# A change to a kernel

A Trainium2 kernel in Tile for eight cores. Each change is traced through the code before it is run; then its result is given, and at the end why.

## The inputs

From the reference program:

~~~python
kernel_name = 'mk_seq_preln_d1_jaxref_r4_bbffd6'
~~~

The reference program's inputs, by name, type and shape, before any split over the cores:

~~~text
L0_attn_hidden_states: bfloat16 [16, 1024, 256]
L0_attn_in_proj_w: bfloat16 [1024, 256]
L0_attn_conv_w: bfloat16 [512, 1, 4]
L0_attn_conv_b: bfloat16 [512]
L0_attn_x_proj_w: bfloat16 [192, 128]
L0_attn_dt_proj_w: bfloat16 [512, 16]
L0_attn_dt_proj_b: bfloat16 [512]
L0_attn_A_log: bfloat16 [512, 16]
L0_attn_Dskip: bfloat16 [512]
L0_attn_out_proj_w: bfloat16 [256, 512]
L0_ffn_w_gate: bfloat16 [704, 256]
L0_ffn_w_up: bfloat16 [704, 256]
L0_ffn_w_down: bfloat16 [256, 704]
~~~

## The kernel

This version passes the check below. Lines that stand in the diff are not repeated here, as marked.

~~~python
import concourse.bass as bass
import concourse.tile as tile
from concourse import mybir
ACT = mybir.ActivationFunctionType
ALU = mybir.AluOpType
AX = mybir.AxisListType
F32 = mybir.dt.float32
BF = mybir.dt.bfloat16
I16 = mybir.dt.int16
I32 = mybir.dt.int32
T = 512
NT = T // 128
NJ = T // 32
NC = 4
H, N, D, DM, FI = 4, 16, 128, 256, 704
EPS = 1e-5
GROUPS = [list(range(8))]
ALL8 = ("core_a", "core_b", "hbm")
def input_shard_spec():
    return {
        "L0_attn_hidden_states": (ALL8, None, None),
        "L0_ffn_w_gate": (ALL8, None),
        "L0_ffn_w_up": (ALL8, None),
        "L0_ffn_w_down": (ALL8, None),
    }
def kernel(tc, ins, outs):
    nc = tc.nc
    V, G, S, PE = nc.vector, nc.gpsimd, nc.scalar, nc.tensor
    hs = ins["L0_attn_hidden_states"]
    out = outs[0]
    with (
        tc.sbuf_pool(name="const", bufs=1) as cp,
        tc.sbuf_pool(name="wload", bufs=1) as wl,
# ... lines 34 to 51 stand in the diff
            return pmm.tile([128, 1024], BF, name="mm", tag="mm")
        def copy(dst, src):
            S.activation(dst, src, ACT.Copy)
        def load_x(c):
            b, q = divmod(c, 2)
            x = big.tile([128, NT, DM], BF, name="x", tag="x", bufs=3)
            nc.sync.dma_start(out=x[:], in_=hs[b, q * T:(q + 1) * T, :].rearrange("(a p) k -> p a k", p=128))
            return x
        x0 = load_x(0)
        win = sp.tile([128, 8, DM], BF, name="win", tag="s4", bufs=3)
        wsrc = ins["L0_attn_in_proj_w"][:, :].rearrange("(a p) k -> p a k", p=128)
        nc.sync.dma_start(out=win[:, 0:4], in_=wsrc[:, 0:4])
        cw = cp.tile([128, H, 4], BF, name="cw")
        nc.scalar.dma_start(out=cw[:], in_=ins["L0_attn_conv_w"][:, :, :].rearrange("(h p) o k -> p h (o k)", p=128))
        xw = cp.tile([96, 2, 128], BF, name="xw")
        nc.scalar.dma_start(out=xw[:], in_=ins["L0_attn_x_proj_w"][:, :].rearrange("(a p) k -> p a k", p=96))
        dtw = cp.tile([128, H, 16], BF, name="dtw")
        nc.scalar.dma_start(out=dtw[:], in_=ins["L0_attn_dt_proj_w"][:, :].rearrange("(h p) k -> p h k", p=128))
        alog = cp.tile([128, H, N], BF, name="alog")
        nc.scalar.dma_start(out=alog[:], in_=ins["L0_attn_A_log"][:, :].rearrange("(h p) k -> p h k", p=128))
        cb = cp.tile([128, H], BF, name="cb")
        dtb = cp.tile([128, H], BF, name="dtb")
        dsk = cp.tile([128, H], BF, name="dsk")
        with nc.allow_non_contiguous_dma(reason="small per-channel vectors"):
            nc.scalar.dma_start(out=cb[:], in_=ins["L0_attn_conv_b"][:].rearrange("(h p) -> p h", p=128))
            nc.scalar.dma_start(out=dtb[:], in_=ins["L0_attn_dt_proj_b"][:].rearrange("(h p) -> p h", p=128))
            nc.scalar.dma_start(out=dsk[:], in_=ins["L0_attn_Dskip"][:].rearrange("(h p) -> p h", p=128))
        nc.sync.dma_start(out=win[:, 4:8], in_=wsrc[:, 4:8])
        wo = sp.tile([128, 2, 1024], BF, name="wo", tag="cc", bufs=2)
        nc.sync.dma_start(out=wo[:, :, 0:512], in_=ins["L0_attn_out_proj_w"][:, :].rearrange("(a p) k -> p a k", p=128))
        wgu = wl.tile([88, 2, DM], BF, name="wgu")
        nc.sync.dma_start(out=wgu[:, 0, :], in_=ins["L0_ffn_w_gate"][:, :])
        nc.sync.dma_start(out=wgu[:, 1, :], in_=ins["L0_ffn_w_up"][:, :])
        wdn = wl.tile([128, 176], BF, name="wdn")
        nc.sync.dma_start(out=wdn[:], in_=ins["L0_ffn_w_down"][:, :].rearrange("m (s f) -> (m s) f", s=4))
        ident = cp.tile([128, 128], BF, name="ident")
        G.memset(ident[:], 0.0)
        G.affine_select(out=ident[:], in_=ident[:], compare_op=ALU.not_equal, fill=1.0,
# ... lines 90 to 102 stand in the diff
            inv = wl.tile([128, 16], F32, name="qinv")
            V.tensor_reduce(sc[0:p, 0:nb], x3, AX.X, ALU.max, apply_absolute_value=True)
            V.tensor_scalar(sc[0:p, 0:nb], sc[0:p, 0:nb], 1.0 / 6.0, 1e-12, ALU.mult, ALU.max)
            V.reciprocal(inv[0:p, 0:nb], sc[0:p, 0:nb])
            V.tensor_scalar(inv[0:p, 0:nb], inv[0:p, 0:nb], 1.0 - 2.0 ** -22, None, ALU.mult)
            v = wl.tile([128, 256], F32, name="qv")
            m = wl.tile([128, 256], F32, name="qm")
            vv, mm = v[0:p, 0:nb * 16], m[0:p, 0:nb * 16]
            v3 = vv.rearrange("p (b i) -> p b i", i=16)
            V.tensor_tensor(v3, x3, inv[0:p, 0:nb].unsqueeze(2).to_broadcast([p, nb, 16]), ALU.mult)
            V.tensor_scalar(mm.bitcast(I32), vv.bitcast(I32), 0x7F800000, None, ALU.bitwise_and)
            V.tensor_scalar(mm, mm, 1.0, 6291456.0, ALU.max, ALU.mult)
            V.tensor_tensor(vv, vv, mm, ALU.add)
            V.tensor_tensor(vv, vv, mm, ALU.subtract)
            if half:
                V.tensor_scalar(sc[0:p, 0:nb], sc[0:p, 0:nb], 0.5, None, ALU.mult)
            V.tensor_tensor(dst.rearrange("p (b i) -> p b i", i=16), v3,
                            sc[0:p, 0:nb].unsqueeze(2).to_broadcast([p, nb, 16]), ALU.mult)
        def quant_a(dst, src, nb, last):
            x3 = src.rearrange("p (b i) -> p b i", i=16)
            x4 = src.rearrange("p (b r j) -> p b r j", r=8, j=2)
            sc = wk.tile([128, 64], F32, name="asc", bufs=3)
            inv = wk.tile([128, 64], F32, name="ainv", bufs=3)
            sc2 = wk.tile([128, 64, 2], BF, name="asc2", bufs=3)
            inv2 = wk.tile([128, 64, 2], BF, name="ainv2", bufs=3)
            V.tensor_reduce(sc[:, 0:nb], x3, AX.X, ALU.max, apply_absolute_value=True)
            yield
            V.tensor_scalar(sc[:, 0:nb], sc[:, 0:nb], 1.0 / 6.0, 1e-12, ALU.mult, ALU.max)
            yield
            V.reciprocal(inv[:, 0:nb], sc[:, 0:nb])
            copy(sc2[:, 0:nb, :], sc[:, 0:nb].unsqueeze(2).to_broadcast([128, nb, 2]))
            yield
            V.tensor_copy(inv2[:, 0:nb, :], inv[:, 0:nb].unsqueeze(2).to_broadcast([128, nb, 2]))
            yield
            v = wk.tile([128, 1024], BF, name="av", bufs=2)
            m = wk.tile([128, 1024], BF, name="am", bufs=2)
            vv, mm = v[:, 0:nb * 16], m[:, 0:nb * 16]
            v4 = vv.rearrange("p (b r j) -> p b r j", r=8, j=2)
            V.tensor_tensor(v4, x4, inv2[:, 0:nb, :].unsqueeze(2).to_broadcast([128, nb, 8, 2]), ALU.mult)
            yield
            V.tensor_scalar(mm.bitcast(I16), vv.bitcast(I16), 0x7F80, None, ALU.bitwise_and)
            yield
            V.tensor_scalar(mm, mm, 1.0, 96.0, ALU.max, ALU.mult)
            yield
            V.tensor_tensor(vv, vv, mm, ALU.add)
            yield
            V.tensor_tensor(vv, vv, mm, ALU.subtract)
            yield
            E = V if last else G
            E.tensor_tensor(dst.rearrange("p (b r j) -> p b r j", r=8, j=2), v4,
                            sc2[:, 0:nb, :].unsqueeze(2).to_broadcast([128, nb, 8, 2]), ALU.mult)
            yield
        aneg = cp.tile([128, H * N], F32, name="aneg")
        wct = cp.tile([128, H, 4, 2, 128], BF, name="wct")
        wzt = cp.tile([128, H, 2, 128], BF, name="wzt")
        xwt = cp.tile([128, 192], BF, name="xwt")
        dtwt = cp.tile([16, H, 128], BF, name="dtwt")
        wot = cp.tile([128, H, 2, 128], BF, name="wot")
        dd = cp.tile([128, H, 128], BF, name="dd")
        def transposes(srcs, parts, dst):
            p = srcs[0].shape[0]
            ps = bank_bf()
            for i, s in enumerate(srcs):
                PE.transpose(ps[0:parts, i * p:(i + 1) * p], s, ident[0:p, 0:p])
            copy(dst, ps[0:parts, 0:len(srcs) * p])
        def prep_conv(h):
            ws = sp.tile([128, 8, DM], BF, name="ws", tag="sc", bufs=2)
            for k in range(4):
                V.tensor_scalar(ws[:, k, :], win[:, h, :], cw[:, h, k:k + 1], None, ALU.mult)
            transposes([ws[:, k, kb * 128:(kb + 1) * 128] for k in range(4) for kb in range(2)], 128,
                       wct[:, h].rearrange("p a b c -> p (a b c)"))
        def layernorm(src, dst):
            st = wk.tile([128, NT, 6], F32, name="lnst")
            mv = wk.tile([128, NT, 2], F32, name="lnmv")
            rs = wk.tile([128, NT], F32, name="lnrs")
            for i in range(NT):
                V.bn_stats(st[:, i, :], src(i))
                if i:
                    V.bn_aggr(mv[:, i - 1, :], st[:, i - 1, :])
                if i % 2:
                    yield
            V.bn_aggr(mv[:, NT - 1, :], st[:, NT - 1, :])
            yield
            V.tensor_scalar(rs[:], mv[:, :, 1], EPS, None, ALU.add)
            yield
            G.tensor_tensor(rs[:], rs[:], neghalf[:, 0:NT], ALU.pow)
            yield
            yield
            yield
            for i in range(NT):
                V.tensor_scalar(dst(i), src(i), mv[:, i, 0:1], rs[:, i:i + 1], ALU.subtract, ALU.mult)
                if i % 2:
                    yield
        xnt_of = {}
        fr = {}
        def g_front(c):
            first = c == 0
            x = x0 if first else load_x(c)
            xn = wk.tile([128, NT, DM], BF, name="xn", bufs=1)
            yield from layernorm(lambda i: x[:, i, :], lambda i: xn[:, i, :])
            if first:
                prep_conv(0)
            xnt = big.tile([128, 2, 3 + T], BF, name="xnt", tag="xnt", bufs=2)
            if c % 2 == 0:
                G.memset(xnt[:, :, 0:3], 0.0)
            else:
                G.tensor_copy(xnt[:, :, 0:3], xnt_of[c - 1][:, :, T:T + 3])
            yield from take(1)
            ps = bank_bf()
            for kb in range(2):
                for i in range(NT):
                    PE.transpose(ps[:, (kb * NT + i) * 128:(kb * NT + i + 1) * 128], xn[:, i, kb * 128:(kb + 1) * 128], ident[:])
            yield
            copy(xnt[:, :, 3:3 + T], ps[:].rearrange("p (a b) -> p a b", a=2))
# ... lines 217 to 344 stand in the diff
            h, n = divmod(r, N)
            return c, h, n
        def emit_cc(slot):
            c, h, n = where(slot * NG)
# ... lines 349 to 376 stand in the diff
            s4 = s4_of.pop(slot)
            if q == 0:
                copy(carry[b][:, h * N + n:h * N + n + NG], s4[:, :, T - 1])
            sc = sp.tile([128, NG, T], BF, name="sc", tag="sc", bufs=2)
            G.tensor_tensor(sc[:], s4[:], cc_of.pop(slot)[:], ALU.mult)
            sc_of[slot] = sc
        def emit_y(slot, k):
            c, h, n = where(slot * NG + k)
            if n == 0:
                y_of[c, h] = py.tile([128, T], F32, name="y")
# ... lines 387 to 396 stand in the diff
            last = c == NC - 1
            x2 = big.tile([128, NT, DM], F32, name="x2", tag="x2", bufs=1)
            for i2 in range(NT // 2):
                yield from take(1)
                ps = bank_f32([128, 2, DM])
                for a in range(2):
                    i = 2 * i2 + a
                    for h in range(H):
                        PE.matmul(ps[:, a, :], f["yz"][h][:, i * 128:(i + 1) * 128], wot[:, h].rearrange("p a b -> p (a b)"),
                                  start=(h == 0), stop=False)
                    PE.matmul(ps[:, a, :], ident[:], f["x"][:, i, :], start=False, stop=True)
                yield
                copy(x2[:, 2 * i2:2 * i2 + 2, :], ps[:])
                give(1)
            yield
            xn2 = wk.tile([128, NT, DM], BF, name="xn2", tag="xnq", bufs=2)
            yield from layernorm(lambda i: x2[:, i, :], lambda i: xn2[:, i, :])
            xq = wk.tile([128, NT, DM], BF, name="xq", tag="xnq", bufs=2)
            yield from quant_a(xq[:].rearrange("p a k -> p (a k)"), xn2[:].rearrange("p a k -> p (a k)"), 64, last)
            yield from take(1)
            ps = bank_bf()
            for kb in range(2):
                for i in range(NT):
                    PE.transpose(ps[:, (kb * NT + i) * 128:(kb * NT + i + 1) * 128], xq[:, i, kb * 128:(kb + 1) * 128], ident[:])
            yield
            xqt = big.tile([128, 2, T], BF, name="xqt", tag="xqt", bufs=1)
            copy(xqt[:].rearrange("p a b -> p (a b)"), ps[:])
            give(1)
            f["x2"], f["xqt"] = x2, xqt
            yield
        wall = cp.tile([128, 8, 608], BF, name="wall")
        def g_weights():
            mine = wl.tile([128, 608], BF, name="mine")
            G.memset(mine[:], 0.0)
            wq = wl.tile([88, 2, DM], BF, name="wq")
            for a in range(2):
                quant_w(wq[:, a, :], wgu[:, a, :], 16, 88, a == 0)
                yield
            wdq = wl.tile([128, 176], BF, name="wdq")
            quant_w(wdq[:], wdn[:], 11, 128, False)
            yield
            yield from take(1)
            ps = bank_bf()
            for a in range(2):
                for kb in range(2):
                    o = (a * 2 + kb) * 88
                    PE.transpose(ps[:, o:o + 88], wq[:, a, kb * 128:(kb + 1) * 128], ident[0:88, 0:88])
            yield
            copy(mine[:, 0:352], ps[:, 0:352])
            give(1)
            yield from take(1)
            ps = bank_bf()
            for fb in range(2):
                PE.transpose(ps[0:88, fb * 128:(fb + 1) * 128], wdq[:, fb * 88:(fb + 1) * 88], ident[:])
            yield
            copy(mine[0:88, 352:608].rearrange("p (s f m) -> p f s m", s=4, f=2),
                 ps[0:88, 0:256].rearrange("p (f m s) -> p f s m", f=2, s=4))
            give(1)
            yield
            yield
            with tc.collective(replica_groups=GROUPS, shared_outs=[wall[:]], sems=1) as cc:
                (recv,) = cc.sems
                inc = cc.remote_dma_broadcast_einops(wall[:], mine[:], remote_sem=recv, repeat="R p f -> S p R f")
                cc.wait_inc(recv, inc, acquire=[wall[:]])
            yield
        def g_ffn(c, i):
            f = fr[c]
            last = c == NC - 1
            b, q = divmod(c, 2)
            hh = wk.tile([128, 2, 352], BF, name="hh", bufs=2)
            def mm(half):
                gp = bank_f32([128, 4, 88])
                up = bank_f32([128, 4, 88])
                for a, ps in ((0, gp), (1, up)):
                    for kb in range(2):
                        o = (a * 2 + kb) * 88
                        PE.matmul(ps[:], f["xqt"][:, kb, i * 128:(i + 1) * 128], wall[:, half * 4:half * 4 + 4, o:o + 88],
                                  start=(kb == 0), stop=(kb == 1))
                return gp, up
            for half in range(2):
                yield from take(2)
                gp, up = mm(half)
                yield
                th = wk.tile([128, 352], F32, name="th", bufs=2)
                ub = wk.tile([128, 352], BF, name="ub", bufs=2)
                S.activation(th[:], gp[:].rearrange("p a b -> p (a b)"), ACT.Tanh)
                copy(ub[:], up[:].rearrange("p a b -> p (a b)"))
                yield
                sg = wk.tile([128, 352], BF, name="sg", bufs=2)
                V.scalar_tensor_tensor(sg[:], th[:], 1.0, gp[:].rearrange("p a b -> p (a b)"), ALU.add, ALU.mult)
                give(2)
                yield
                V.tensor_tensor(hh[:, half, :], sg[:], ub[:], ALU.mult)
            yield
            hq = wk.tile([128, FI], BF, name="hq", bufs=2)
            yield from quant_a(hq[:], hh[:].rearrange("p a b -> p (a b)"), 44, last)
            if not last:
                yield
            yield from take(1)
            ps = bank_bf()
            for k in range(8):
                PE.transpose(ps[0:88, k * 128:(k + 1) * 128], hq[:, k * 88:(k + 1) * 88], ident[:])
            yield
            hqt = wk.tile([88, 8, 128], BF, name="hqt", bufs=2)
            copy(hqt[:].rearrange("p a b -> p (a b)"), ps[0:88, :])
            give(1)
            yield
            yield from take(1)
            ps = bank_f32([128, 8, 32])
            for k in range(8):
                PE.matmul(ps[:], hqt[:, k, :], wall[0:88, :, 352 + k * 32:352 + (k + 1) * 32], start=(k == 0), stop=(k == 7))
            yield
            o = big.tile([128, DM], BF, name="o", tag="o", bufs=2)
            V.tensor_tensor(o[:], ps[:].rearrange("p a b -> p (a b)"), f["x2"][:, i, :], ALU.add)
            give(1)
            yield
            yield
            every = big.tile([128, 8, DM], BF, name="every", tag="every", bufs=2)
            with tc.collective(replica_groups=GROUPS, shared_outs=[every[:]], sems=1) as cc:
                (recv,) = cc.sems
                inc = cc.remote_dma_broadcast_einops(every[:], o[:], remote_sem=recv, repeat="R p f -> S p R f")
                cc.wait_inc(recv, inc, acquire=[every[:]])
            dst = out[:, :, :].rearrange("(r b) (q a p) k -> b q a p r k", b=2, q=2, p=128)[b, q]
            nc.sync.dma_start(out=dst[i], in_=every[:])
            yield
        def run(*gens):
            gens = list(gens)
            while gens:
                for g in list(gens):
                    if next(g, "end") == "end":
# ... lines 527 to 546 stand in the diff
                blocked = bool(ffn_wait) or any(t == "f" for t, _ in active)
# ... lines 548 to 598 stand in the diff
~~~

## The check

Each version is built for the chip and then run in the instruction-level simulator with its race detector on. The run must end, and the outputs must be finite and agree with the reference within bounds. A version can fail by a data race, a semaphore race, a deadlock, NaN or inf, wrong values, a read of memory that it has not written, or a refusal by the build. The simulator fills memory that was never written with NaN and refuses most reads of bytes that still belong to an earlier tile. Tile gives a tile its slot at its first write; tiles of one tag take their slots in the order in which the code first writes them, while other ready work may be reordered; a deadlock over slots is found when the kernel is built.

## Change 1, to the kernel above

~~~diff
--- before.py
+++ after.py
@@ -34,18 +34,19 @@
         tc.sbuf_pool(name="big", bufs=2) as big,
         tc.sbuf_pool(name="work", bufs=2) as wk,
         tc.sbuf_pool(name="ssm", bufs=2) as sp,
-        tc.psum_pool(name="pmm", bufs=4) as pmm,
-        tc.psum_pool(name="pb", bufs=3) as pb,
+        tc.psum_pool(name="pmm", bufs=3) as pmm,
+        tc.psum_pool(name="pb", bufs=2) as pb,
         tc.psum_pool(name="py", bufs=1) as py,
         tc.tile_pool(name="dram", bufs=2, space=bass.MemoryType.DRAM) as dp,
     ):
         live = [0]
         def take(k):
-            while live[0] + k > 4:
+            while live[0] + k > 3:
                 yield
             live[0] += k
         def give(k):
             live[0] -= k
+        NG = 4
         def bank_f32(shape):
             return pmm.tile(shape, F32, name="mmf", tag="mm")
         def bank_bf():
@@ -90,13 +91,13 @@
                         base=0, pattern=[[-1, 128]], channel_multiplier=1)
         neghalf = cp.tile([128, 8], F32, name="neghalf")
         G.memset(neghalf[:], -0.5)
-        m32 = cp.tile([128, 32], BF, name="m32")
-        G.memset(m32[:], 0.0)
-        for g in range(4):
-            G.affine_select(out=m32[:], in_=m32[:], compare_op=ALU.not_equal, fill=1.0,
-                            base=-32 * g, pattern=[[-1, 32]], channel_multiplier=1)
-        mask = cp.tile([128, 32, N], BF, name="mask")
-        G.tensor_copy(mask[:], m32[:].unsqueeze(2).to_broadcast([128, 32, N]))
+        zero = sp.tile([128, NG, T], BF, name="zero", tag="s4", bufs=3)
+        G.memset(zero[:], 0.0)
+        bd_d = [dp.tile([H, 32 * 8208], BF, name=f"bd_d{i}", bufs=1) for i in range(2)]
+        def zero_dram():
+            for t in bd_d:
+                for h in range(H):
+                    nc.scalar.dma_start(out=t[h, 0:32 * 8192].rearrange("(p f) -> p f", p=128), in_=zero[:].rearrange("p a b -> p (a b)"))
         def quant_w(dst, src, nb, p, half):
             x3 = src.rearrange("p (b i) -> p b i", i=16)
             sc = wl.tile([128, 16], F32, name="qsc")
@@ -217,128 +218,129 @@
             give(1)
             xnt_of[c] = xnt
             yield
-            xhs, zss, ccs, deltas, dus = [], [], [], [], []
-            for h in range(H):
-                if first and h:
-                    prep_conv(h)
-                if h % 2 == 0:
-                    yield from take(2)
+            xh = big.tile([128, H, T], BF, name="xh", tag="xh", bufs=2)
+            zs = big.tile([128, H, T], BF, name="zs", tag="zs", bufs=2)
+            delta = big.tile([128, H, T], BF, name="delta", tag="delta", bufs=2)
+            bt = big.tile([128, NJ * N], BF, name="bt", tag="bt", bufs=1)
+            bd = big.tile([128, NJ, 32, N], BF, name="bd", tag="bd", bufs=2)
+            dut = big.tile([128, NJ, 128], BF, name="dut", tag="dut", bufs=2)
+            f = fr[c] = dict(x=x, xh=xh, zs=zs, cc={}, delta=delta, bd=bd, dut=dut, yz=[])
+            bdd = bd_d[c % 2]
+            groups = [[0], [1, 2, 3]] if first else [[0, 1, 2, 3]]
+            for gi, grp in enumerate(groups):
+                lo, hi = grp[0], grp[-1] + 1
+                for h in grp:
+                    if first and h:
+                        prep_conv(h)
+                    yield from take(1)
+                    ps = bank_f32([128, 512])
+                    for k in range(4):
+                        for kb in range(2):
+                            PE.matmul(ps[:], wct[:, h, k, kb, :], xnt[:, kb, k:k + 512],
+                                      start=(k == 0 and kb == 0), stop=(k == 3 and kb == 1))
+                        if k == 1:
+                            yield
+                    yield
+                    S.activation(xh[:, h, :], ps[:], ACT.Identity, bias=cb[:, h:h + 1])
+                    give(1)
+                if first and gi == 0:
+                    transposes([xw[:, a, :] for a in range(2)], 128, xwt[:])
+                    transposes([dtw[:, h, :] for h in range(H)], 16, dtwt[:].rearrange("p a b -> p (a b)"))
+                if gi == len(groups) - 1:
+                    if first:
+                        transposes([win[:, 4 + h, kb * 128:(kb + 1) * 128] for h in range(H) for kb in range(2)], 128,
+                                   wzt[:].rearrange("p a b c -> p (a b c)"))
+                        transposes([wo[:, a, hh * 128:(hh + 1) * 128] for hh in range(H) for a in range(2)], 128,
+                                   wot[:].rearrange("p a b c -> p (a b c)"))
+                    for h in range(H):
+                        yield from take(1)
+                        ps = bank_f32([128, 512])
+                        for kb in range(2):
+                            PE.matmul(ps[:], wzt[:, h, kb, :], xnt[:, kb, 3:515], start=(kb == 0), stop=(kb == 1))
+                        yield
+                        copy(zs[:, h, :], ps[:])
+                        give(1)
+                    yield
+                S.activation(xh[:, lo:hi, :], xh[:, lo:hi, :], ACT.Silu)
+                if gi == len(groups) - 1:
+                    S.activation(zs[:], zs[:], ACT.Silu)
+                yield
+                yield from take(1)
                 ps = bank_f32([128, 512])
-                for k in range(4):
-                    for kb in range(2):
-                        PE.matmul(ps[:], wct[:, h, k, kb, :], xnt[:, kb, k:k + 512],
-                                  start=(k == 0 and kb == 0), stop=(k == 3 and kb == 1))
-                    if k == 1:
-                        yield
-                xh = big.tile([128, T], BF, name="xh", tag="xh", bufs=8)
-                xhs.append((xh, ps))
-                yield
-                if h % 2:
-                    for hh in (h - 1, h):
-                        S.activation(xhs[hh][0][:], xhs[hh][1][:], ACT.Silu, bias=cb[:, hh:hh + 1])
-                    give(2)
-                    yield
-            xhs = [a for a, _ in xhs]
-            if first:
-                transposes([win[:, 4 + h, kb * 128:(kb + 1) * 128] for h in range(H) for kb in range(2)], 128,
-                           wzt[:].rearrange("p a b c -> p (a b c)"))
-                transposes([xw[:, a, :] for a in range(2)], 128, xwt[:])
-                transposes([dtw[:, h, :] for h in range(H)], 16, dtwt[:].rearrange("p a b -> p (a b)"))
-                transposes([wo[:, a, hh * 128:(hh + 1) * 128] for hh in range(H) for a in range(2)], 128,
-                           wot[:].rearrange("p a b c -> p (a b c)"))
-            pss = []
-            for h in range(H):
-                if h % 2 == 0:
-                    yield from take(2)
-                ps = bank_f32([128, 512])
-                for kb in range(2):
-                    PE.matmul(ps[:], wzt[:, h, kb, :], xnt[:, kb, 3:515], start=(kb == 0), stop=(kb == 1))
-                pss.append(ps)
-                if h % 2:
-                    yield
-                    for hh in (h - 1, h):
-                        zs = big.tile([128, T], BF, name="zs", tag="zs", bufs=8)
-                        zss.append(zs)
-                        S.activation(zs[:], pss[hh][:], ACT.Silu)
-                    give(2)
-                    yield
-            bt = big.tile([128, NJ * N], BF, name="bt", tag="bt", bufs=1)
-            yield from take(1)
-            ps = bank_f32([128, 512])
-            for h in range(H):
-                for j in range(NJ):
-                    PE.matmul(ps[32 * h:32 * h + 32, j * N:(j + 1) * N], xhs[h][:, 32 * j:32 * j + 32],
-                              xwt[:, h * 48 + 16:h * 48 + 32], start=True, stop=True)
-                if h % 2:
-                    yield
-            copy(bt[:], ps[:, 0:NJ * N])
-            give(1)
-            yield
-            bds = [big.tile([128, 4, 32, N], BF, name="bd", tag="bd", bufs=8) for _ in range(4)]
-            def blockdiag(j2):
-                E = V if first else G
-                E.tensor_tensor(bds[j2 // 2][:, (j2 % 2) * 2:(j2 % 2) * 2 + 2],
-                                mask[:].unsqueeze(1).to_broadcast([128, 2, 32, N]),
-                                bt[:].rearrange("p (j n) -> p j n", n=N)[:, 2 * j2:2 * j2 + 2].unsqueeze(2).to_broadcast([128, 2, 32, N]),
-                                ALU.mult)
-            for hp in range(0, H, 2):
-                dtrs, pts = [], []
-                for h in (hp, hp + 1):
-                    yield from take(2)
-                    pd = bank_f32([128, 512])
-                    PE.matmul(pd[0:16, :], xwt[:, h * 48:h * 48 + 16], xhs[h][:], start=True, stop=True)
-                    pc = bank_f32([128, 512])
-                    PE.matmul(pc[0:16, :], xwt[:, h * 48 + 32:h * 48 + 48], xhs[h][:], start=True, stop=True)
-                    yield
-                    dtr = wk.tile([16, T], BF, name="dtr", bufs=2)
-                    copy(dtr[:], pd[0:16, :])
-                    cr = wk.tile([16, T], BF, name="cr", bufs=2)
-                    copy(cr[:], pc[0:16, :])
-                    give(2)
-                    c_d = dp.tile([16, T], BF, name="c_d", bufs=8)
-                    nc.sync.dma_start(out=c_d[:, :], in_=cr[:])
-                    ccs.append(c_d)
-                    dtrs.append(dtr)
-                    blockdiag(h * 2)
-                    yield
-                yield from take(2)
-                for h, dtr in zip((hp, hp + 1), dtrs):
-                    pt = bank_f32([128, 512])
-                    PE.matmul(pt[:], dtwt[:, h, :], dtr[:], start=True, stop=True)
-                    pts.append(pt)
-                blockdiag(hp * 2 + 1)
-                yield
-                for h, pt in zip((hp, hp + 1), pts):
-                    delta = big.tile([128, T], BF, name="delta", tag="delta", bufs=8)
-                    S.activation(delta[:], pt[:], ACT.Softplus, bias=dtb[:, h:h + 1])
-                    deltas.append(delta)
-                give(2)
-                yield
-                for h in (hp, hp + 1):
-                    du = wk.tile([128, T], BF, name="du", bufs=4)
-                    E = V if first else G
-                    E.tensor_tensor(du[:], deltas[h][:], xhs[h][:], ALU.mult)
-                    dus.append(du)
-                blockdiag(hp * 2 + 3)
-                yield
-            dut = big.tile([128, NJ, 128], BF, name="dut", tag="dut", bufs=2)
-            for half in range(2):
-                yield from take(1)
-                ps = bank_bf()
-                for h in range(H):
-                    for jj in range(8):
-                        j = half * 8 + jj
-                        PE.transpose(ps[32 * h:32 * h + 32, jj * 128:(jj + 1) * 128], dus[h][:, 32 * j:32 * j + 32], ident[:])
+                for h in grp:
+                    for j in range(NJ):
+                        PE.matmul(ps[32 * h:32 * h + 32, j * N:(j + 1) * N], xh[:, h, 32 * j:32 * j + 32],
+                                  xwt[:, h * 48 + 16:h * 48 + 32], start=True, stop=True)
                     if h % 2:
                         yield
-                copy(dut[:, half * 8:half * 8 + 8, :].rearrange("p a b -> p (a b)"), ps[:])
+                yield
+                for h in (grp if len(grp) == 3 else [None]):
+                    r = slice(32 * lo, 32 * hi) if h is None else slice(32 * h, 32 * h + 32)
+                    copy(bt[r, :], ps[r, 0:NJ * N])
                 give(1)
-                yield
-            fr[c] = dict(x=x, xh=xhs, zs=zss, cc=ccs, delta=deltas, bd=bds, dut=dut, yz=[])
-        carry = [cp.tile([128, H * N], BF, name=f"carry{b}") for b in range(2)]
-        NG = 4
-        NTILE = NC * H * N
-        LAE, LAF, LAC, LAY = 4, 2, 1, 2
+                for h in grp:
+                    nc.sync.dma_start(
+                        out=bdd[h, :].rearrange("(t x) -> t x", x=8208)[:, 0:8192].rearrange("t (j y) -> t j y", y=512)[:, :, 0:N],
+                        in_=bt[32 * h:32 * h + 32, :].rearrange("p (j n) -> p j n", n=N))
+                    nc.sync.dma_start(out=bd[32 * h:32 * h + 32, :, :, :].rearrange("p j t n -> p (j t n)"),
+                                      in_=bdd[h, 0:32 * 8192].rearrange("(t x) -> t x", x=8192))
+                yield
+                dus = {}
+                for hp in range(lo, hi, 2):
+                    hs2 = [h for h in (hp, hp + 1) if h < hi]
+                    dtcs, pts = [], []
+                    for h in hs2:
+                        yield from take(1)
+                        pd = bank_f32([128, 512])
+                        PE.matmul(pd[0:48, :], xwt[:, h * 48:h * 48 + 48], xh[:, h, :], start=True, stop=True)
+                        yield
+                        dtc = wk.tile([48, T], BF, name="dtc", bufs=2)
+                        copy(dtc[:], pd[0:48, :])
+                        give(1)
+                        c_d = dp.tile([16, T], BF, name="c_d", bufs=8)
+                        nc.sync.dma_start(out=c_d[:, :], in_=dtc[32:48, :])
+                        f["cc"][h] = c_d
+                        dtcs.append(dtc)
+                        yield
+                    yield from take(len(hs2))
+                    for h, dtc in zip(hs2, dtcs):
+                        pt = bank_f32([128, 512])
+                        PE.matmul(pt[:], dtwt[:, h, :], dtc[0:16, :], start=True, stop=True)
+                        pts.append(pt)
+                    yield
+                    for h, pt in zip(hs2, pts):
+                        S.activation(delta[:, h, :], pt[:], ACT.Softplus, bias=dtb[:, h:h + 1])
+                    give(len(hs2))
+                    yield
+                    for h in hs2:
+                        du = wk.tile([128, T], BF, name="du", bufs=4)
+                        E = V if first and gi == 0 else G
+                        E.tensor_tensor(du[:], delta[:, h, :], xh[:, h, :], ALU.mult)
+                        dus[h] = du
+                    yield
+                if not (first and gi == 0):
+                    yield
+                    yield
+                for half in range(2):
+                    yield from take(1)
+                    ps = bank_bf()
+                    for h in grp:
+                        for jj in range(8):
+                            j = half * 8 + jj
+                            PE.transpose(ps[32 * h:32 * h + 32, jj * 128:(jj + 1) * 128], dus[h][:, 32 * j:32 * j + 32], ident[:])
+                        if h % 2:
+                            yield
+                    yield
+                    for h in (grp if len(grp) == 3 else [None]):
+                        r = slice(32 * lo, 32 * hi) if h is None else slice(32 * h, 32 * h + 32)
+                        copy(dut[r, half * 8:half * 8 + 8, :].rearrange("p a b -> p (a b)"), ps[r, :])
+                    give(1)
+                    yield
+                if first and gi == 0:
+                    yield "go"
+        carry = [cp.tile([128, H * N], F32, name=f"carry{b}") for b in range(2)]
+        NP = NC * H * N // 2
+        LAE, LAF, LAC, LAY = 3, 1, 1, 2
         da_of, bp_of, cc_of, s4_of, sc_of, y_of = {}, {}, {}, {}, {}, {}
         def where(i):
             c, r = divmod(i, H * N)
@@ -349,28 +351,34 @@
             cc = sp.tile([128, NG, T], BF, name="cc", tag="cc", bufs=2)
             nc.sync.dma_start(out=cc[:], in_=fr[c]["cc"][h][n:n + NG, :].unsqueeze(0).to_broadcast([128, NG, T]))
             cc_of[slot] = cc
-        def emit_exp(i):
-            c, h, n = where(i)
-            da = sp.tile([128, T], F32, name="da", bufs=LAE + 2)
-            S.activation(da[:], fr[c]["delta"][h][:], ACT.Exp, scale=aneg[:, h * N + n:h * N + n + 1])
-            da_of[i] = da
-        def emit_fill(i):
-            c, h, n = where(i)
+        def emit_exp(p):
+            c, h, n = where(2 * p)
+            da = sp.tile([128, 2, T], F32, name="da", bufs=LAE + 1)
+            for k in range(2):
+                S.activation(da[:, k, :], fr[c]["delta"][:, h, :], ACT.Exp, scale=aneg[:, h * N + n + k:h * N + n + k + 1])
+            da_of[p] = da
+        def emit_fill(p):
+            c, h, n = where(2 * p)
             bd, dut = fr[c]["bd"], fr[c]["dut"]
-            bp = pb.tile([128, T], F32, name="bp")
+            bp = pb.tile([128, 2 * T], F32, name="bp")
             for j in range(NJ):
-                PE.matmul(bp[:, 32 * j:32 * j + 32], dut[32 * h:32 * h + 32, j, :], bd[j // 4][32 * h:32 * h + 32, j % 4, :, n],
+                PE.matmul(bp[:, 64 * j:64 * j + 64], dut[32 * h:32 * h + 32, j, :], bd[32 * h:32 * h + 32, j, :, n:n + 2],
                           start=True, stop=True)
-            bp_of[i] = bp
-        def emit_scan(i):
-            c, h, n = where(i)
+            bp_of[p] = bp
+        def emit_scan(p):
+            c, h, n = where(2 * p)
             b, q = divmod(c, 2)
-            slot, k = divmod(i, NG)
+            slot, k = divmod(2 * p, NG)
             if k == 0:
                 s4_of[slot] = sp.tile([128, NG, T], BF, name="s4", tag="s4", bufs=3)
             s4 = s4_of[slot]
-            hn = h * N + n
-            V.tensor_tensor_scan(s4[:, k, :], da_of.pop(i)[:], bp_of.pop(i)[:], 0.0 if q == 0 else carry[b][:, hn:hn + 1], ALU.mult, ALU.add)
+            da, bp = da_of[p], bp_of[p]
+            for kk in range(2):
+                hn = h * N + n + kk
+                V.tensor_tensor_scan(s4[:, k + kk, :], da[:, kk, :], bp[:].rearrange("p (t k) -> p k t", k=2)[:, kk],
+                                     0.0 if q == 0 else carry[b][:, hn:hn + 1], ALU.mult, ALU.add)
+                if kk == 0:
+                    yield
         def emit_prod(slot):
             c, h, n = where(slot * NG)
             b, q = divmod(c, 2)
@@ -387,10 +395,10 @@
             y = y_of[c, h]
             PE.matmul(y[:], ident[:], sc_of[slot][:, k, :], start=(n == 0), stop=False)
             if n == N - 1:
-                PE.matmul(y[:], dd[:, h, :], fr[c]["xh"][h][:], start=False, stop=True)
+                PE.matmul(y[:], dd[:, h, :], fr[c]["xh"][:, h, :], start=False, stop=True)
         def emit_yz(c, h):
-            yz = big.tile([128, T], BF, name="yz", tag="yz", bufs=5)
-            V.tensor_tensor(yz[:], y_of.pop((c, h))[:], fr[c]["zs"][h][:], ALU.mult)
+            yz = big.tile([128, T], BF, name="yz", tag="yz", bufs=4)
+            V.tensor_tensor(yz[:], y_of.pop((c, h))[:], fr[c]["zs"][:, h, :], ALU.mult)
             fr[c]["yz"].append(yz)
         def g_back(c):
             f = fr[c]
@@ -527,20 +535,23 @@
                         gens.remove(g)
         ET = mybir.EngineType
         with tc.manual_schedule(engines={ET.PE, ET.Activation, ET.DVE, ET.Pool}):
-            run(g_front(0))
+            zero_dram()
+            front = g_front(0)
+            while next(front) != "go":
+                pass
             S.activation(aneg[:], alog[:].rearrange("p h n -> p (h n)"), ACT.Exp)
             V.tensor_scalar(aneg[:], aneg[:], -1.0, None, ALU.mult)
             for h in range(H):
                 V.tensor_scalar(dd[:, h, :], ident[:], dsk[:, h:h + 1], None, ALU.mult)
             for s_ in range(LAC):
                 emit_cc(s_)
-            for i in range(LAE):
-                emit_exp(i)
-            for i in range(LAF):
-                emit_fill(i)
-            PER = H * N
-            active, ffn_wait, later = [("w", g_weights())], [], []
-            front = None
+            for p in range(LAE):
+                emit_exp(p)
+            for p in range(LAF):
+                emit_fill(p)
+            PER = H * N // 2
+            SL = NG // 2
+            active, ffn_wait = [("w", g_weights())], []
             def side(reps):
                 if ffn_wait and sum(1 for t, _ in active if t == "f") < 2:
                     active.append(("f", g_ffn(*ffn_wait.pop(0))))
@@ -548,51 +559,54 @@
                 for a in list(active):
                     if a[0] == "b" and blocked:
                         continue
-                    for _ in range(2 if a[0] == "b" else reps):
+                    for _ in range(reps):
                         if a in active and next(a[1], "end") == "end":
                             active.remove(a)
-            for i in range(NTILE + LAY * NG + 1):
-                c, pos = divmod(i, PER)
-                if pos == 0 and c + 1 < NC:
+            def step_front(k):
+                nonlocal front
+                for _ in range(k):
+                    if front is not None and next(front, "end") == "end":
+                        front = None
+            for p in range(NP + LAY * SL + 1):
+                c, pos = divmod(p, PER)
+                if pos == 0 and 0 < c + 1 < NC and c > 0:
                     front = g_front(c + 1)
-                while pos >= PER - LAE - 4 and front is not None:
-                    if next(front, "end") == "end":
-                        front = None
-                    else:
+                if c == 0 and front is None and 1 not in xnt_of and pos >= 10:
+                    front = g_front(1)
+                limit = PER - LAE - 2 if (c > 0 or pos > PER // 2) else 3
+                while front is not None and (pos >= PER - LAE - 2 or (c == 0 and 3 <= pos < 10)):
+                    step_front(1)
+                    side(1)
+                if p < NP:
+                    if p % SL == 0 and p // SL + LAC < NP // SL:
+                        emit_cc(p // SL + LAC)
+                    if p + LAF < NP:
+                        emit_fill(p + LAF)
+                    if p + LAE < NP:
+                        emit_exp(p + LAE)
+                    for _ in emit_scan(p):
+                        step_front(1)
                         side(1)
-                if i < NTILE:
-                    if i % NG == 0 and i // NG + LAC < NTILE // NG:
-                        emit_cc(i // NG + LAC)
-                    if i + LAE < NTILE:
-                        emit_exp(i + LAE)
-                    if i + LAF < NTILE:
-                        emit_fill(i + LAF)
-                    emit_scan(i)
-                for fn in later:
-                    fn()
-                later = []
-                ys, yk = divmod(i - LAY * NG, NG)
-                if 0 <= ys < NTILE // NG:
+                ys, yk = divmod(2 * (p - LAY * SL), NG)
+                done = None
+                if 0 <= ys < NP // SL:
                     emit_y(ys, yk)
+                    emit_y(ys, yk + 1)
                     yc, yh, yn = where(ys * NG + yk)
-                    if yn == N - 1:
-                        def fin(yc=yc, yh=yh):
-                            emit_yz(yc, yh)
-                            if yh == H - 1:
-                                def seq(yc=yc):
-                                    yield
-                                    yield from g_back(yc)
-                                    ffn_wait.extend((yc, t) for t in range(NT))
-                                active.append(("b", seq()))
-                        later.append(fin)
-                if i < NTILE and i % NG == NG - 1:
-                    emit_prod(i // NG)
-                if front is not None and pos >= 4:
-                    if next(front, "end") == "end":
-                        front = None
-                side(1 + i % 2)
-            while active or ffn_wait or later:
-                for fn in later:
-                    fn()
-                later = []
+                    if yn == N - 2:
+                        done = (yc, yh)
+                if p < NP and p % SL == SL - 1:
+                    emit_prod(p // SL)
+                step_front(1)
                 side(1)
+                if done is not None:
+                    yc, yh = done
+                    emit_yz(yc, yh)
+                    if yh == H - 1:
+                        def seq(yc=yc):
+                            yield
+                            yield from g_back(yc)
+                            ffn_wait.extend((yc, t) for t in range(NT))
+                        active.append(("b", seq()))
+            while active or ffn_wait:
+                side(1)
~~~

### Trace

**Step 1: the hunks, in order.**
- Pools: `pmm` 4→3, `pb` 3→2, and the `take` limit 4→3.
- The mask tiles go. `zero` (tag `s4`), DRAM `bd_d0/1` and `zero_dram` arrive.
- `g_front`: `xh`, `zs`, `delta`, `bd` become one tile each with bufs=2. Chunk 0 is split into groups [0] and [1,2,3]. The block diagonal goes through DRAM. dt and C come from one 48-row matmul, with a "go" yield after group 0.
- `carry` becomes F32. `LAE, LAF, LAC, LAY = 3, 1, 1, 2`, of which `LAE` and `LAF` now count pairs.
- `da` is [128,2,T] with bufs 4, `bp` is [128,1024] F32, and the scan is a generator that yields once.
- `yz` bufs 5→4; indexing changes to match.
- Main loop: 128 pairs, and `side(reps)` now gives every task `reps` steps, always called with 1.

**Step 2: PSUM.** `mm` is 2 KiB, so 3 banks. `bp` is 4 KiB, so 2×2 = 4 banks. `y` takes 1. The total is exactly 8. The slice `bp[:, 64*j:64*j+64]` stays in the first bank for j=0..7 and in the second for j=8..15. Each output fits one bank, as the Trainium skill's PSUM page requires.

**Step 3: DRAM diagonal.** The write lands at t·8208 + j·512 + n = t·8192 + j·512 + 16t + n, which is the diagonal block of row t. The maximum is 31·8208+7680+15 = 262143, the last element that `t[h, 0:32*8192]` zeroes (128·2048 = 262144). Every element read has been written. Both accesses go through the same tile `bdd`, whose dependencies Tile tracks.

**Step 4: operands.** `pd[0:48]` holds dt in rows 0–15, B in 16–31 and C in 32–47. `dtc[0:16]` matches `dtwt`, and `dtc[32:48]` is C. The three-head group copies 32 partitions per head, each on a quadrant boundary. The scan reads one tensor from PSUM and one from SBUF, which is legal for VectorE.

**Step 5: space.** `da` grows by 4096 B. Against that, `dtr`/`cr`→`dtc` saves 2048, `yz` 1024 and the masks 1088, while `carry` adds 256. The net is +192 B.

**Step 6: `da`, `bp`, `sc`, `cc`.** At pair p, `emit_exp(p+3)` makes four live `da`, and `emit_fill(p+1)` makes two live `bp`; both equal their bufs. Product s is written at p=2s+1 and read by `emit_y` at 2s+4 and 2s+5. Product s+2 comes after that read, so two `sc` slots suffice. `ws3` at p=2 takes `ws2`'s slot while product 0 keeps its own. `wo` is read by the end of the forced front at p=3, before product 1 needs `cc` slot 1. These close.

**Step 7: uncounted banks.** Can `transposes`, which never calls `take`, exceed three banks? In p=0..3 only `g_weights` is active and holds at most 1, while the front holds 0 when it calls `transposes`. Two of three are used, so it closes.

**Step 8: front against old chunks.** From chunk 1 on, `g_front(c+1)` starts at pos 0 with two steps per pair. Layernorm alone has 9 yields, and the old `xh` and `zs` are last read at pos 3, so their slots are free in time.

**Step 9: `yz` with 4 slots.** One chunk fills all four slots. `yz(c,0..3)` are released only by the matmuls of `g_back(c)` at i2=1. `yz(c+1,0)` is written at pos 11 of chunk c+1 (the last pair of h=0 is pos 7, plus lag 4). Is `g_back(c)` always issued by then? It is skipped while `blocked = bool(ffn_wait) or any(t == "f" ...)`.

**Step 10: counting side calls.** Each pair gives two: one in the scan, one at the end. Let S1 be the first call at p=36, since back 0 is appended at the end of p=35.
- Back: seq 1; matmul yields 2; a yield 1; layernorm 9; `quant_a` 10; transposes and copy 2; ending call 1. That is 26, so back 0 ends at S26 (p=48).
- One ffn needs 25 calls: 6 for the halves, 1, 10 in `quant_a`, 1, then 2 + 1 + 3 + the ending call. `take(2)` under a limit of 3 lets only one ffn hold gate/up banks at a time. f0 starts at S27, stalls at S30 and S31, and ends at S53.
- The front is also held up; the forced loop at p=59 (pos 27) adds about 4 calls.
- f2 starts at S54. f3 waits, then stalls for banks, and ends at S82, in p=74.

Back 1 takes its first step (the bare yield in `seq`) at S83, in the scan of p=75. `emit_yz(2,0)` follows in that same p=75, with all four `yz` slots still held by chunk 1.

**Step 11: does the queue order recover at p=76?** VectorE holds `yz(2,0)` waiting for a slot. TensorE gets `emit_fill(77)`, which can go, then, if back 1 runs one call later than counted, back 1's i2=0 matmuls at S85. Next comes `emit_y` for (2,1), whose `y` needs the only `py` slot. That slot is released by `emit_yz(2,0)`, the blocked instruction. The i2=1 matmuls that would free `yz(1,0)` would then come only at S86, behind `emit_y` on TensorE. `manual_schedule` names PE and DVE, so these orders stand as written. That would be a cycle: DVE waits for a `yz` slot, its release waits for PE work behind `emit_y`, and `emit_y` waits for DVE.

**Step 12: is this only a one-call margin?** At chunk 1 it is narrow, so chunk 3 is checked. Back 1 ends near S109, and its four ffns need about 57 more calls, until about S166. `yz(3,0)` is written at p=107, about S148. Back 2, appended at p=99, is still blocked by ffn 1 there. A chunk needs about 83 calls and gets roughly 64 to 70. The backlog grows, and small counting errors do not save it. At chunk 3 the margin is several pairs, beyond the one spare `bp` slot as well.

**Step 13: remaining places.** `x` has three slots. x3 is loaded at p=64 while back 0 read x0 near S3, so it is free. `x2` with bufs 1 is protected by `blocked`. No task holds a bank while taking another, so the generators themselves do not livelock and the trace of instructions finishes.

**Step 14: weighing.** The DRAM diagonal, PSUM size and operands close. The `yz` ring at 4, with one side step per call, leaves `emit_yz` ahead of the back matmuls that free its slot. That is certain in the written order and is met when slots are assigned. The forecast is a slot deadlock found at build.

Verdict before the run: it deadlocks (chance of passing: 10 in 100).

### Result

The version deadlocked.

~~~text
concourse.bass_interp.DeadlockException: Deadlock detected!
Tile da_5145 (needed by I-5146, InstActivation from kernel.py::358) is waiting for a slot of tag 'da' (without tag= or offset=, a tile's tag is its name) of pool 'ssm' (bufs=4); all of that tag's slots are held by da_4995, da_5036, da_5071, da_5112.
Tile yz_5091 (needed by I-5092, InstTensorTensor from kernel.py::401) is waiting for a slot of tag 'yz' (without tag= or offset=, a tile's tag is its name) of pool 'big' (bufs=4); all of that tag's slots are held by yz_3752, yz_4126, yz_4486, yz_4781.
Tile y_5123 (needed by I-5124, InstMatmult from kernel.py::396) is waiting for a slot of tag 'y' (without tag= or offset=, a tile's tag is its name) of pool 'py' (bufs=1); all of that tag's slots are held by y_4817.
Tile cc_5160 (needed by I-5161, InstDMACopy from kernel.py::352) is waiting for a slot of tag 'cc' (without tag= or offset=, a tile's tag is its name) of pool 'ssm' (bufs=2); all of that tag's slots are held by cc_5017, cc_5093.
If the tiles on a line above must be live at the same time, raise bufs= for their tag or give some of them another tag.
Core 0, ins I-5116, InstTensorScalarPtr from kernel.py::378 deadlocked waiting for instruction I-5092, InstTensorTensor from kernel.py::401 to start in instruction I-5116
Core 0, ins I-5119, InstTensorTensor from kernel.py::142 deadlocked waiting for instruction I-5116, InstTensorScalarPtr from kernel.py::378 to start in instruction I-5119
Core 0, ins I-5120, InstReciprocal from kernel.py::133 deadlocked waiting for instruction I-5119, InstTensorTensor from kernel.py::142 to start in instruction I-5120
Core 0, ins I-5122, InstTensorScalarPtr from kernel.py::378 deadlocked waiting for instruction I-5116, InstTensorScalarPtr from kernel.py::378 to start in instruction I-5122
Core 0, ins I-5122, InstTensorScalarPtr from kernel.py::378 deadlocked waiting for instruction I-5120, InstReciprocal from kernel.py::133 to start in instruction I-5122
[cut]
~~~

## Trying a fix

Steps 9 to 12 found it: `yz_5091` is `emit_yz`'s tile, the four `yz` holders are the previous chunk's, and `y_5123` waits on `y_4817` behind it. The repair must issue the previous `g_back` matmuls before `emit_yz` reuses a slot; a fifth slot leaves the growing backlog.

~~~diff
--- before.py
+++ after.py
@@ -418,4 +418,5 @@
                 give(1)
             yield
+            f["yz"].clear()
             xn2 = wk.tile([128, NT, DM], BF, name="xn2", tag="xnq", bufs=2)
             yield from layernorm(lambda i: x2[:, i, :], lambda i: xn2[:, i, :])
@@ -602,4 +603,7 @@
                 if done is not None:
                     yc, yh = done
+                    while yc > 0 and yh == 0 and fr[yc - 1]["yz"]:
+                        step_front(1)
+                        side(1)
                     emit_yz(yc, yh)
                     if yh == H - 1:
~~~

All eight matmul groups of the previous chunk now precede the first reuse of a `yz` slot, so four slots suffice. The loop steps front and side together, so a bank held by either is given back. The old chunk's `xh` and `zs` are free since pos 3, so an advanced front is safe. No space is added. A race or a value error hidden behind the build failure remains the main risk. Chance of passing: 66 in 100.

The patched version passed the check.

The run confirms that the patched order builds and passes; the patched version was not run on a chip. It cures the fault: the loop writes the old chunk's `g_back` matmuls before `emit_yz` claims a slot. The `clear()` and the loop were tested only together. FFN and back steps may be bunched before the first `emit_yz` of chunks 1 to 3. "All eight matmul groups" is false: `NT = 4` gives four groups.

## Why change 1 failed

The stated check and the message give the deciding rule. Slots of one tag are granted in written order, and under `manual_schedule` each named engine keeps its written order. The uses that free a slot must therefore be able to run without waiting for the claim that needs it. Writing them before the claim secures that here. Uses written after it on another engine can still free the slot, but not when they stand behind work that waits for the claim, as the `y` matmul did on TensorE. Before the change, a fifth `yz` slot, two steps per call for a "b" task and `side(1 + i % 2)` on every tile gave these lines more room.

On a chip. The build stops while the instructions are being ordered, so no program exists and nothing reaches a chip.

The trace in hindsight. The forecast was right. Steps 9 and 12 decided it.

Steps 10 and 11 place the stall too precisely. Step 11's "back 1's i2=0 matmuls at S85" is false for the stall that happened: the side call between scans I-5116 and I-5122 holds two `quant_a` operations, I-5119 and I-5120, so FFN tasks were active and the back was still blocked. The stall was also not at step 10's "in that same p=75, with all four `yz` slots still held by chunk 1": `yz` ids advance by about 42 per pair, which fits pair 107 better, the case that step 12 described.

The `py` link in step 11 is confirmed by `y_5123` and `y_4817`. The patched version leaves one side step per call and four slots in place, and passes once the order is forced before the claim.

To carry over. When a change cuts the steps given to background generators and shrinks a slot ring they release, compare calls needed per chunk with calls supplied, over all chunks, and check that the releasing instructions are written before the next claim on the ring, or at least not behind anything that waits for that claim.
